# A change to a kernel

A Trainium2 kernel in raw Bass. Each change is traced through the code before it is run; then its result is given, and at the end why.

## The inputs

From the reference program:

~~~python
kernel_name = 'mk_hybrid_d1_jaxref_r4_739cc8'
~~~

The reference program's inputs, by name, type and shape:

~~~text
L0_attn_a_x: float32 [8, 512, 256]
L0_attn_a_attn_W: float32 [256, 512]
L0_attn_a_attn_b: float32 [512]
L0_attn_a_freq_W: float32 [512, 64]
L0_attn_a_freq_b: float32 [64]
L0_attn_a_out_W: float32 [128, 256]
L0_attn_a_out_b: float32 [256]
L0_attn_a_proj_W: float32 [256, 256]
L0_attn_a_proj_b: float32 [256]
L0_attn_a_identity: float32 [256]
L0_attn_b_Wq: float32 [256, 256]
L0_attn_b_Wk: float32 [256, 256]
L0_attn_b_Wv: float32 [256, 256]
L0_attn_b_Wo: float32 [256, 256]
L0_attn_b_gamma: float32 [16]
L0_attn_b_beta: float32 [16]
L0_ffn_Wg: float32 [256, 1024]
L0_ffn_bg: float32 [1024]
L0_ffn_Wu: float32 [256, 1024]
L0_ffn_bu: float32 [1024]
L0_ffn_Wd: float32 [1024, 256]
L0_ffn_bd: float32 [256]
L0_ffn_Wq: float32 [256, 512]
L0_ffn_keys: float32 [4, 64, 2, 64]
L0_ffn_down_embed: float32 [1024, 256]
L0_ffn_up_embed: float32 [1024, 256]
~~~

## The kernel

This version passes the check below. Parts that the changes do not touch are left out, as marked.

~~~python
from contextlib import ExitStack
import math
import concourse.bass as bass
from concourse import mybir
F32 = mybir.dt.float32
F32R = mybir.dt.float32r
BF16 = mybir.dt.bfloat16
U16 = mybir.dt.uint16
I16 = mybir.dt.int16
I32 = mybir.dt.int32
ACT = mybir.ActivationFunctionType
ALU = mybir.AluOpType
AX = mybir.AxisListType
P = 128
B, T, C = 8, 512, 256
KC = C // P
TJ = T // P
# ... lines 18 to 22 left out
DCD, NEXP, H, NKEYS, KPH = 1024, 1024, 4, 64, 8
# ... lines 24 to 29 left out
HEADS, FEAT = 16, 16
HEAD_ROWS = 32
# ... lines 32 to 39 left out
START = 1
# ... lines 41 to 82 left out
def setup(nc, w, io, sem):
    with ExitStack() as ctx:
        def tmp(name, shape, dt=F32):
            return ctx.enter_context(nc.sbuf_tensor(name, shape, dt))
# ... lines 87 to 131 left out
        for j in range(P // HEAD_ROWS):
            rows = slice(HEAD_ROWS * j, HEAD_ROWS * j + FEAT)
# ... lines 134 to 142 left out
        def turned(src, dst):
# ... lines 144 to 175 left out
        for q in range(2):
            for h in range(H):
                rows = slice(q * NKEYS, (q + 1) * NKEYS)
# ... lines 179 to 183 left out
        with nc.Block() as block:
# ... lines 185 to 209 left out
            def _(pool):
                pool.memset(w.gamma[:], 0.0)
                pool.memset(w.beta[:], 0.0).then_inc(features_cleared, 1)
                pool.memset(w.ident[:], 0.0).then_inc(steps, 1)
# ... lines 214 to 218 left out
                pool.memset(w.first_ones[:, T:2 * T], 0.0).then_inc(bias_cleared, 1)
# ... lines 220 to 235 left out
                for h in range(H):
                    rows = w.sel[32 * h:32 * h + 32]
# ... lines 238 to 247 left out
            def _(pe):
                pe.wait_ge(loaded, 16 * len(loads))
                pe.wait_ge(ident_ready, 1)
                for n, (products, m, dst, scale) in enumerate(jobs):
# ... lines 252 to 255 left out
                    if products[0][1] is None:
                        pe.transpose(out, products[0][0], w.ident[:]).then_inc(job_done, 1)
# ... lines 258 to 265 left out
            def _(act):
                act.wait_ge(steps, 4 + 2 * H)
                act.activation(w.selb[:], w.sel[:], ACT.Copy)
                for split, whole, made in ((w.deT, deT, transposes), (w.wsim, wsim, len(jobs))):
                    act.wait_ge(job_out, made)
                    act.activation(split[:, 0], whole[:], ACT.Copy).then_inc(upper_made, 1)
            @block.vector
            def _(dve):
# ... lines 274 to 287 left out
                dve.tensor_scalar(brow[0:1, f0 + NF:f0 + 2 * NF], fq_row[:], 1.0 / TURN, 0.25,
                                  ALU.mult, ALU.add).then_inc(chain, 1)
# ... lines 290 to 303 left out
def add_bias(pe, w, out, name, g, times=1):
    a, b = BIAS[name]
    rows = slice(32 * g, 32 * g + 32)
    parts = spread(w.bias3[rows, a:b], 1, times) if times > 1 else w.bias3[rows, a:b]
    return pe.matmul(out, w.ones3[rows, :], parts, start=True, stop=True)
def scan_attention(nc, w, sem):
    with ExitStack() as ctx:
        def tmp(name, shape, dt=F32):
            return [ctx.enter_context(nc.sbuf_tensor(f"{name}{lane}", shape, dt)) for lane in range(2)]
# ... lines 313 to 316 left out
        xn = tmp("a_xn", [P, TJ, C])
# ... lines 318 to 321 left out
        whole, turns, wave = tmp("a_whole", [P, T]), tmp("a_turns", [P, T]), tmp("a_wave", [P, T])
        pause, idle = tmp("a_pause", [P, 1]), tmp("a_idle", [P, 1])
        peak, scale = tmp("a_peak", [P, TJ]), tmp("a_scale", [P, TJ, 2])
        S = w.scan_signals
# ... lines 326 to 333 left out
        with nc.Block() as block:
            @block.vector
            def _(dve):
# ... lines 337 to 347 left out
                def normalise(r):
                    for l in range(2):
                        dve.wait_ge(S.rstd_ready, nth(r, 1, 0, l) + START)
                        for j in range(TJ):
                            dve.tensor_scalar(xn[l][:, j, :], w.x[:, bass.ds(r * 2 * TJ + l * TJ + j, 1), :],
                                              mv[l][:, j, 0:1], rstd[l][:, j:j + 1],
                                              ALU.subtract, ALU.mult).then_inc(S.xn_ready, 1)
                def a_round(i, last):
# ... lines 356 to 358 left out
                    for s in range(NS):
# ... lines 360 to 363 left out
                        for l in range(2):
# ... lines 365 to 370 left out
                            dve.tensor_scalar(peak[l][:], peak[l][:], 1e-6, None, ALU.add).then_inc(S.peak_eps, 1)
# ... lines 372 to 377 left out
                            else:
                                dve.wait_ge(S.v_ready, nth(i, 1, 0, l) + START)
                                for j in range(TJ):
                                    dve.scalar_tensor_tensor(out=y[l][:, j, :], in0=zb[l][:, j * C:(j + 1) * C],
                                                             scalar=scale[l][:, j, 0:1], in1=v[l][:, j, :],
                                                             op0=ALU.mult, op1=ALU.mult).then_inc(S.y_ready, 1)
# ... lines 384 to 387 left out
                    for l in range(2):
                        dve.wait_ge(S.proj_psum, nth(i, 1, 0, l) + START)
                        xs = w.x[:, bass.ds((i * 2 + l) * TJ, TJ), :].rearrange("p j c -> p (j c)")
                        dve.tensor_tensor(xs, zb[l][:], xs, ALU.add).then_inc(S.x_added, 1)
# ... lines 392 to 397 left out
            def _(pool):
                with pool.Fori(0, ROUNDS) as i:
                    for l in range(2):
                        pool.wait_ge(S.mv_ready, i * (2 * TJ) + (l + 1) * TJ + START)
                        pool.wait_ge(S.xn_ready, i * (2 * TJ) + START)
                        pool.tensor_tensor(rstd[l][:], mv[l][:, :, 1], w.eps[:, 0:TJ], ALU.add).then_inc(S.var_eps, 1)
# ... lines 404 to 407 left out
            def _(pe):
# ... lines 409 to 428 left out
                with pe.Fori(0, ROUNDS) as i:
                    for l in range(2):
                        pe.wait_ge(S.xn_ready, i * (2 * TJ) + (l + 1) * TJ + START)
                        pe.wait_ge(S.x_added, i * 2 + START)
                        turn_to(l, xn[l], zb[l]).then_inc(S.xT_psum, 1)
# ... lines 434 to 466 left out
                    for l in range(2):
                        pe.wait_ge(S.y_ready, i * (2 * TJ) + (l + 1) * TJ + START)
# ... lines 469 to 475 left out
            def _(act):
                with act.Fori(0, ROUNDS) as i:
                    act.activation(idle[0][:], w.eps[:, 0:1], ACT.Sin)
                    for l in range(2):
                        act.wait_ge(S.xT_psum, nth(i, 1, 0, l) + START)
                        act.activation(xT[l][:].rearrange("p k t -> p (k t)"), zb[l][:], ACT.Copy).then_inc(S.xT_ready, 1)
                    for l in range(2):
                        act.wait_ge(S.z_psum, halves(i, 0, l, 1) + START)
                        act.activation(v[l][:].rearrange("p j c -> p (j c)"), zb[l][:], ACT.Copy).then_inc(S.v_ready, 1)
                    for s in range(NS):
                        for l in range(2):
                            act.wait_ge(S.f_psum, nth(i, NS, s, l) + START)
                            act.activation(whole[l][:], fb[l][:], ACT.Copy, bias=MAGIC).then_inc(S.whole_ready, 1)
# ... lines 489 to 491 left out
                    for l in range(2):
                        act.wait_ge(S.y_psum, nth(i, 1, 0, l) + START)
                        act.activation(xT[l][:].rearrange("p k t -> p (k t)"), zb[l][:], ACT.Copy).then_inc(S.xT_ready, 1)
def experts_ffn(nc, w, io, sem, tag):
    with ExitStack() as ctx:
        def tmp(name, shape, dt=F32):
            return ctx.enter_context(nc.sbuf_tensor(f"{tag}_{name}", shape, dt))
# ... lines 499 to 508 left out
        xn = tmp("xn", [P, TJ, C])
# ... lines 510 to 515 left out
        hT = tmp("hT", [P, 2, KC, T], F32R)
# ... lines 517 to 540 left out
        S = w.ffn_signals[tag]
        ROUNDS = B
        RANK_STEPS = 44
        readers = {"x": "both", "m": "act", "r": "act", "g": "both", "d": "both", "s": "act", "z": "dve",
                   "o": "dve", "S": "act", "R": "dve"}
        prepare = [("x", 0), ("m", 0), ("m", 1)]
# ... lines 547 to 550 left out
        after = order.index(("R", 2 * TURN_X_IN + 1)) + 1
        each = order[:after] + prepare[:1] + order[after:] + prepare[1:]
        assert len(each) % 3 == 0
        steady = Turns(each, readers, prepare, each, S)
        final = Turns(order, readers, prepare, each, S)
        start = Turns(prepare, readers, [], [], S)
        def wide(turns, name):
            return two[turns.place(name)]
# ... lines 559 to 567 left out
        with nc.Block() as block:
# ... lines 569 to 574 left out
            def _(dve):
                dve.memset(over_cols[:], 0.0)
                def moments(r, tiles):
                    for j in tiles:
                        dve.bn_stats(stats[:, j, :], w.x[:, bass.ds(r * TJ + j, 1), :]).then_inc(S.stats_ready, 1)
# ... lines 580 to 583 left out
                def rest_of_hT(i, turns):
                    dve.wait_ge(*turns.act_has_read(i, ("x", 0)))
                    dve.tensor_tensor(hT[:, 1].rearrange("p k t -> p (k t)"), wide(turns, ("x", 0))[:],
                                      hT[:, 0].rearrange("p k t -> p (k t)").bitcast(F32), ALU.subtract
                                      ).then_inc(S.dve_read, 1)
                def add_x(r):
                    dve.wait_ge(S.mix_used, r * FC + FC + START)
                    xs = w.x[:, bass.ds(r * TJ, TJ), :].rearrange("p j c -> p (j c)")
                    dve.tensor_tensor(xs, acc[:], xs, ALU.add).then_inc(S.x_added, 1)
                def a_round(i, turns, first, last):
# ... lines 594 to 602 left out
                    def highest(t):
                        if t % 2 == 0:
                            dve.wait_ge(S.sim_first, i * 2 + t // 2 + 1 + START)
                        else:
                            dve.wait_ge(*steady.act_has_read(i - 1, ("m", t // 2)))
# ... lines 608 to 641 left out
                    def gated(f):
# ... lines 643 to 645 left out
                        dve.scalar_tensor_tensor(out=gated_at[f], in0=wide(turns, ("g", f))[:, T:2 * T],
                                                 scalar=w.bu[:, f:f + 1], in1=gate[:, f % 2, :],
                                                 op0=ALU.add, op1=ALU.mult).then_inc(S.dve_read, 1)
# ... lines 649 to 698 left out
                    link("rows", dve.tensor_tensor(row_sum, row_sum, expo[:, 0], ALU.mult))
# ... lines 700 to 702 left out
                    dve.tensor_reduce(total[:], row_sum, AX.X, ALU.add).then_inc(S.total_ready, 1)
# ... lines 704 to 736 left out
                    dve.wait_ge(*turns.filled(i, ("d", 0)))
                    codes = wide(turns, ("d", 0))[:].bitcast(I16).rearrange("p (q t) -> p q t", t=T)
                    dve.tensor_scalar(digitsT[:, 2:4, :], codes[:, 2:4, :], 1.0 / 2048, None, ALU.mult
                                      ).then_inc(S.dve_read, 1)
                    dve.wait_ge(*turns.filled(i, ("z", 0)))
                    dve.tensor_copy(scoreT[:, 2:4, :].rearrange("p q t -> p (q t)"), wide(turns, ("z", 0))[:]
                                    ).then_inc(S.dve_read, 1)
# ... lines 744 to 746 left out
                    def mix(c):
                        both = pairs[c % 2]
                        dve.wait_ge(S.heads_added, i * FC + c + 1 + START)
                        dve.tensor_tensor(both[:, 0, :], both[:, 0, :], both[:, 1, :], ALU.add).then_inc(S.mix_step, 1)
# ... lines 751 to 762 left out
                    for u in range(UNITS):
# ... lines 764 to 766 left out
                        dve.wait_ge(*turns.filled(i, ("R", u)))
                        dve.scalar_tensor_tensor(out=two_heads, in0=wide(turns, ("R", u))[:], scalar=PICKED_ABOVE,
                                                 in1=two_heads, op0=ALU.is_gt, op1=ALU.mult).then_inc(S.dve_read, 1)
                        if u == UNITS - 2:
                            last_rows = E[96:P, c % 2, 0]
                            dve.wait_ge(*turns.filled(i, ("o", 0)))
                            dve.wait_ge(*turns.dve_has_read(i, ("R", u)))
                            dve.tensor_tensor(last_rows, wide(turns, ("o", 0))[96:P, 0:T], last_rows, ALU.add
                                              ).then_inc(S.dve_read, 1)
# ... lines 776 to 793 left out
            def _(pool):
                def deviations(r):
                    pool.wait_ge(S.xn_ready, r * TJ + START)
                    pool.wait_ge(S.mv_ready, r * TJ + TJ + START)
                    pool.tensor_tensor(rstd[:], mv[:, :, 1], w.eps[:, 0:TJ], ALU.add).then_inc(S.var_eps, 1)
# ... lines 799 to 814 left out
            def _(pe):
                def claim(i, turns, name):
                    for wait in turns.free(i, name):
                        pe.wait_ge(*wait)
                    return wide(turns, name)
# ... lines 820 to 824 left out
                def turn_x(i, turns, r):
# ... lines 826 to 831 left out
                    mm.then_inc(S.filled, 1)
                def similarities(i, turns, n):
# ... lines 834 to 837 left out
                    for t in (2 * n, 2 * n + 1):
                        mm = three_products(out[:, (t % 2) * 512:(t % 2 + 1) * 512],
                                            lambda a, k: hT[:, a, k, t * P:(t + 1) * P], lambda a, k: w.wsim[:, a, k, :])
                        mm.then_inc(S.filled if t % 2 else S.sim_half, 1)
                def a_round(i, turns, last):
                    def reaches(n):
# ... lines 844 to 848 left out
                        mm.then_inc(S.filled, 1)
                    def gates(f):
# ... lines 851 to 854 left out
                        mm.then_inc(S.filled, 1)
                    def mlp_out(f):
                        pe.wait_ge(*turns.dve_has_read(i, ("g", f)))
                        for j in range(TJ):
                            mm = pe.matmul(acc[:, j * C:(j + 1) * C], gated_at[f][:, j * P:(j + 1) * P], w.wd[:, f, :],
# ... lines 860 to 877 left out
                    out = claim(i, turns, ("d", 0))[:].bitcast(BF16)
                    for q in range(LQ):
                        for t in range(TJ):
                            mm = pe.transpose(out[:, q * T + t * P:q * T + (t + 1) * P],
                                              digits[:, q, t].rearrange("p h r -> p (h r)"), w.identb[:])
                    mm.then_inc(S.filled, 1)
                    for q in range(LQ):
# ... lines 885 to 888 left out
                        if q % 2 == 0:
                            out = claim(i, turns, ("sz"[q // 2], 0))
                        for t in range(TJ):
                            at = q % 2 * T + t * P
                            mm = pe.transpose(out[:, at:at + P], scores[:, q, t].rearrange("p h r -> p (h r)"), w.ident[:])
                        if q % 2:
                            mm.then_inc(S.filled, 1)
                    mlp_out(RAMP_OUT[1])
                    def experts(c):
                        pe.wait_ge(S.mix_ready, i * FC + c + 1 + START)
                        for j in range(TJ):
                            mm = pe.matmul(acc[:, j * C:(j + 1) * C], mixed[c % 2][:, j * P:(j + 1) * P],
                                           w.ue[:, c, :], start=False, stop=True, skip_group_check=True)
                        mm.then_inc(S.mix_used, 1)
                    def fill(name, stationary, moving):
                        u = name[1]
                        lq, hh = u // 4, u // 2 % 2
                        out = claim(i, turns, name)
                        for h in (u % 2 * 2, u % 2 * 2 + 1):
                            rows = slice(32 * h, 32 * h + 32)
                            mm = pe.matmul(out[:, (h % 2) * T:(h % 2 + 1) * T],
                                           stationary[rows, hh].rearrange("r a l -> r (a l)"), moving[rows, lq, :],
                                           start=True, stop=True)
                        mm.then_inc(S.filled, 1)
                    pe.wait_ge(*turns.act_has_read(i, ("s", 0)))
                    pe.wait_ge(*turns.act_has_read(i, ("d", 0)))
                    for c in range(FC):
# ... lines 916 to 924 left out
                        if c == FC - 1:
                            out = claim(i, turns, ("o", 0))
                            for t in range(TJ):
                                mm = pe.matmul(out[96:P, t * P:(t + 1) * P], over_cols[:, t, :], w.ident[:],
                                               start=True, stop=True)
                            mm.then_inc(S.filled, 1)
# ... lines 931 to 947 left out
                with pe.Fori(0, ROUNDS - 1) as i:
                    a_round(i, steady, last=False)
                a_round(ROUNDS - 1, final, last=True)
            @block.scalar
            def _(act):
                def normalise(r):
                    act.wait_ge(S.shift_ready, r + 1 + START)
                    for j in range(TJ):
                        act.activation(xn[:, j, :], w.x[:, bass.ds(r * TJ + j, 1), :], ACT.Identity,
                                       bias=shift[:, j:j + 1], scale=rstd[:, j:j + 1]).then_inc(S.xn_ready, 1)
                def upper_of_hT(i, turns):
                    act.wait_ge(*turns.filled(i, ("x", 0)))
                    act.activation(hT[:, 0].rearrange("p k t -> p (k t)"), wide(turns, ("x", 0))[:], ACT.Copy
                                   ).then_inc(S.act_read, 1)
                def copy_sims(i, turns, r):
                    act.activation(idle[:, 0:1], w.eps[:, 0:1], ACT.Silu)
                    for t in range(TJ):
# ... lines 965 to 967 left out
                        else:
                            act.wait_ge(*turns.filled(i, name))
                        act.activation(sim_row[:, t * 512:(t + 1) * 512],
                                       wide(turns, name)[:, t % 2 * 512:(t % 2 + 1) * 512], ACT.Copy
                                       ).then_inc(S.act_read if t % 2 else S.sim_first, 1)
                def lower_scores(i, t):
                    if t % 2 == 0:
                        act.wait_ge(S.sim_first, i * 2 + t // 2 + 1 + START)
                    else:
                        act.wait_ge(*steady.act_has_read(i - 1, ("m", t // 2)))
                    act.activation(scores[:, :, t, :, NHI:].rearrange("p q h l -> p h q l"),
                                   sim[:, t, 1].rearrange("p h (q l) -> p h q l", l=NHI), ACT.Copy
                                   ).then_inc(S.lo_scores, 1)
                def a_round(i, turns, last):
                    act.wait_ge(S.mix_ready, i * FC + START)
                    def reaches(n):
                        act.wait_ge(*turns.filled(i, ("r", n)))
                        act.activation(reach[:, 2 * n:2 * n + 2, :].rearrange("p c t -> p (c t)"),
                                       wide(turns, ("r", n))[:], ACT.Silu).then_inc(S.act_read, 1)
                    def gates(f):
                        act.wait_ge(*turns.filled(i, ("g", f)))
                        if f >= 2:
                            act.wait_ge(*turns.dve_has_read(i, ("g", f - 2)))
                        act.activation(gate[:, f % 2, :], wide(turns, ("g", f))[:, 0:T], ACT.Silu, bias=w.bg[:, f:f + 1]
                                       ).then_inc(S.act_read, 1)
# ... lines 993 to 1006 left out
                    act.wait_ge(*turns.filled(i, ("d", 0)))
                    codes = wide(turns, ("d", 0))[:].bitcast(I16).rearrange("p (q t) -> p q t", t=T)
                    act.activation(digitsT[:, 0:2, :], codes[:, 0:2, :], ACT.Copy, scale=1.0 / 2048
                                   ).then_inc(S.act_read, 1)
                    act.wait_ge(*turns.filled(i, ("s", 0)))
                    act.activation(scoreT[:, 0:2, :].rearrange("p q t -> p (q t)"), wide(turns, ("s", 0))[:], ACT.Copy
                                   ).then_inc(S.act_read, 1)
                    for u in range(UNITS):
                        c, p = u // 2, u % 2
                        act.wait_ge(*turns.filled(i, ("S", u)))
                        if c >= 2 and p == 0:
                            act.wait_ge(S.heads_added, i * FC + c - 1 + START)
                        act.activation(E[:, c % 2, 2 * p:2 * p + 2].rearrange("p h t -> p (h t)"),
                                       wide(turns, ("S", u))[:], ACT.Exp).then_inc(S.act_read, 1)
                        if u == 2 * TURN_X_IN - 3 and not last:
                            normalise(i + 1)
# ... lines 1023 to 1026 left out
                normalise(0)
                upper_of_hT(0, start)
                copy_sims(0, start, 0)
                for weights, whole, loaded in zip(wgu, whole_gu, weights_loaded):
                    act.wait_ge(loaded, 16)
                    act.activation(weights[:, 0].rearrange("p k n -> p (k n)"), whole, ACT.Copy).then_inc(upper_made, 1)
                with act.Fori(0, ROUNDS - 1) as i:
                    a_round(i, steady, last=False)
                a_round(ROUNDS - 1, final, last=True)
class Turns:
    def __init__(self, order, readers, before, each, S):
        self.order, self.reader = order, readers
        self.before, self.each = before, each
        self.S = S
    def _count(self, names, engine):
        return len([n for n in names if self.reader[n[0]] in (engine, "both")])
    def place(self, name):
        return (len(self.before) + self.order.index(name)) % 3
    def filled(self, i, name):
        return self.S.filled, i * len(self.each) + len(self.before) + self.order.index(name) + 1 + START
    def read(self, i, name):
        [wait] = self._read_to(i, self.order.index(name))
        return wait
    def act_has_read(self, i, name):
# ... lines 1051 to 1056 stand in the diff
        waits = []
        past = self.each if self.each else self.order
        reader = self.reader[(self.order if at >= 0 else past)[at][0]]
        for engine, signal in (("act", self.S.act_read), ("dve", self.S.dve_read)):
            if reader in (engine, "both"):
                extra = (self._count(self.order[:at + 1], engine) if at >= 0
                         else -self._count(past[len(past) + at + 1:], engine))
                waits.append((signal, i * self._count(self.each, engine) + self._count(self.before, engine)
                              + extra + START))
        return waits
    def free(self, i, name):
        at = self.order.index(name) - 3
        return [] if at < 0 and not self.before else self._read_to(i, at)
def linear_attention(nc, w, sem):
    with ExitStack() as ctx:
        def tmp(name, shape, dt=F32):
            return ctx.enter_context(nc.sbuf_tensor(f"b_{name}", shape, dt))
        def psum(name, n):
            return ctx.enter_context(nc.psum_tensor(f"b_{name}", [P, n], F32))
        QH = 4
        GROUPS = HEADS // QH
        UNITS = 3 * GROUPS
# ... lines 1079 to 1081 left out
        T_FROM = 7
        VW = 2 * FEAT
# ... lines 1084 to 1087 left out
        xn = tmp("xn", [P, TJ, C])
        hT = tmp("hT", [P, KC, T])
        qk_rows = tmp("qk", [P, TJ, NG, HEAD_ROWS])
        qk = qk_rows[:, :, :, 0:FEAT]
        var, rms, step = tmp("var", [P, TJ * NG]), tmp("rms", [P, TJ * NG]), tmp("step", [P, TJ * NG])
        mean = tmp("mean", [P, KC, NG])
        squares = tmp("squares", [P, 2, NG, FEAT])
        qkT = [tmp(f"qkT{n}", [P, 2 * GROUPS, T]) for n in range(2)]
# ... lines 1096 to 1101 stand in the diff
        readers = {"s": "act", "t": "act", "x": "act", "v": "dve", "o": "act", "p": "dve"}
# ... lines 1103 to 1116 stand in the diff
            @block.vector
            def _(dve):
                def moments(r):
                    for j in range(TJ):
                        dve.bn_stats(stats[:, j, :], w.x[:, bass.ds(r * TJ + j, 1), :]).then_inc(S.stats_ready, 1)
                    dve.wait_ge(S.stats_ready, r * TJ + TJ + START)
                    dve.memset(pause[:], 0.0)
                    for j in range(TJ):
                        dve.bn_aggr(mv[:, j, :], stats[:, j, :]).then_inc(S.mv_ready, 1)
                def normalise(r):
                    dve.wait_ge(S.rstd_ready, r + 1 + START)
                    for j in range(TJ):
                        dve.tensor_scalar(xn[:, j, :], w.x[:, bass.ds(r * TJ + j, 1), :], mv[:, j, 0:1],
                                          rstd[:, j:j + 1], ALU.subtract, ALU.mult).then_inc(S.xn_ready, 1)
                def variance(r, t):
                    dve.wait_ge(S.squared, r * TJ + t + 1 + START)
                    dve.tensor_reduce(var[:, t * NG:(t + 1) * NG], squares[:, t % 2], AX.X, ALU.add
                                      ).then_inc(S.var_ready, 1)
                def head_deviations(r, p):
# ... lines 1136 to 1139 left out
                    dve.tensor_scalar(v, v, LN_EPS, None, ALU.add).then_inc(S.rms_step, 1)
# ... lines 1141 to 1146 left out
                    dve.scalar_tensor_tensor(out=y, in0=z, scalar=1.5, in1=y, op0=ALU.add, op1=ALU.mult
                                             ).then_inc(S.rms_step, 1)
                    dve.wait_ge(S.rms_step, at + 5)
                    for t in (2 * p, 2 * p + 1):
                        dve.tensor_tensor(qk[:, t], qk[:, t], spread(rms[:, t * NG:(t + 1) * NG], 2, FEAT), ALU.mult
                                          ).then_inc(S.scaled, 1)
                def values(i, turns):
                    for n in range(2):
                        dve.wait_ge(*turns.filled(i, ("v", n)))
                        dve.tensor_copy(va[:, 2 * n:2 * n + 2, :, 0:FEAT], wide(turns, ("v", n))[:, 0:2 * C].rearrange(
                            "p (t h f) -> p t h f", t=2, f=FEAT)).then_inc(S.dve_read, 1)
                def take_outputs(i, g):
                    dve.wait_ge(S.y_psum, i * UNITS + 3 * g + 3 + START)
                    dve.tensor_copy(y_heads[:], yT[:]).then_inc(S.y_copied, 1)
                def divide(i, g):
                    dve.wait_ge(S.y_turned, i * GROUPS + g + 1 + START)
                    y = aux[:].rearrange("p (t h f) -> p t h f", t=TJ, f=VW)
                    dve.tensor_scalar(den[:], y[:, :, :, FEAT], 1e-5, None, ALU.add).then_inc(S.den_step, 1)
# ... lines 1165 to 1176 stand in the diff
                        for _, at in BLOCKS[k]:
# ... lines 1178 to 1188 stand in the diff
                                variance(i + 1, u - 3)
                            if u in (5, 7):
                                head_deviations(i + 1, (u - 5) // 2)
# ... lines 1192 to 1203 stand in the diff
                dve.wait_ge(centred, 1)
                dve.scalar_tensor_tensor(out=rows, in0=spread(mean[:], 3, FEAT), scalar=-1.0 / FEAT, in1=rows,
                                         op0=ALU.mult, op1=ALU.add).then_inc(centred, 1)
                normalise(0)
                dve.wait_ge(S.xn_ready, TJ + START)
                moments(1)
                for t in range(TJ):
                    variance(0, t)
                head_deviations(0, 0)
# ... lines 1213 to 1222 stand in the diff
                    pool.wait_ge(S.xn_ready, r * TJ + START)
                    pool.wait_ge(S.mv_ready, r * TJ + TJ + START)
                    pool.tensor_tensor(rstd[:], mv[:, :, 1], w.eps[:, 0:TJ], ALU.add).then_inc(S.var_eps, 1)
                    pool.wait_ge(S.var_eps, r + 1 + START)
                    pool.tensor_tensor(rstd[:], rstd[:], w.minus_half[:, 0:TJ], ALU.pow).then_inc(S.rstd_ready, 1)
                pool.memset(qk_rows[:, :, :, FEAT:HEAD_ROWS], 0.0).then_inc(padded, 1)
                pool.memset(va[:], 1.0).then_inc(consts, 1)
                deviations(0)
                with pool.Fori(0, B - 1) as r:
                    deviations(r + 1)
            @block.tensor
            def _(pe):
                def claim(i, turns, name):
# ... lines 1236 to 1250 stand in the diff
                                       start=(k == 0), stop=(k == KC - 1))
                    mm.then_inc(S.qk_psum, 1)
                def turn_features(i, turns, r, t):
                    out = claim(i, turns, turned[t])
                    pe.wait_ge(S.scaled, r * TJ + t + 1 + START)
                    for n in range(2 * GROUPS):
                        mm = pe.transpose(out[:, n * P:(n + 1) * P],
                                          qk_rows[:, t, n * QH:(n + 1) * QH].rearrange("p h f -> p (h f)"), w.ident[:])
                    mm.then_inc(S.filled, 1)
                def values(i, turns):
                    for n in range(2):
                        out = claim(i, turns, ("v", n))
                        for t in range(2 * n, 2 * n + 2):
                            for k in range(KC):
                                mm = pe.matmul(out[:, t % 2 * C:(t % 2 + 1) * C], hT[:, k, t * P:(t + 1) * P], w.wvb[:, k, :],
                                               start=(k == 0), stop=(k == KC - 1))
                        mm.then_inc(S.filled, 1)
                def scores(i, turns, n, side):
# ... lines 1269 to 1275 stand in the diff
                            rows = slice(HEAD_ROWS * (2 * q + j), HEAD_ROWS * (2 * q + j + 1))
                            mm = pe.matmul(out[:, j * 512 + at:j * 512 + at + T - kb * P],
                                           qkT[side][rows, GROUPS + g, kb * P:(kb + 1) * P], qkT[side][rows, g, kb * P:T],
                                           start=(b == 0), stop=True, skip_group_check=(b > 0))
                    mm.then_inc(S.filled, 1)
                def outputs(i, u):
                    g, k = u // 3, u % 3
                    pe.wait_ge(S.masked, i * UNITS + u + 1 + START)
                    if k == 0:
                        pe.wait_ge(S.y_copied, i * GROUPS + g + START)
                    for kb, at in BLOCKS[k]:
                        for j in range(QH):
                            mm = pe.matmul(yT[32 * j:32 * j + 32, kb * P:T], va[:, kb, QH * g + j, :],
                                           U[k][:, j, at:at + T - kb * P], start=(kb == 0), stop=True,
                                           skip_group_check=(kb > 0))
                    mm.then_inc(S.y_psum, 1)
                def turn_outputs(i, g):
                    pe.wait_ge(S.y_copied, i * GROUPS + g + 1 + START)
# ... lines 1294 to 1311 stand in the diff
                        for n in (2 * u + 3, 2 * u + 4):
                            if n < 2 * UNITS:
                                scores(i, turns, n, side)
                        if T_FROM <= u < T_FROM + TJ and not last:
                            turn_features(i, turns, i + 1, u - T_FROM)
# ... lines 1317 to 1324 stand in the diff
                            pe.wait_ge(S.y_ready, i * GROUPS + u // 3 - 1 + START)
                            turn_outputs(i, u // 3 - 1)
                        if 2 <= u < 2 + TJ and not last:
                            if u == 2:
                                pe.wait_ge(*turns.read(i, ("x", 0)))
# ... lines 1330 to 1339 stand in the diff
                pe.wait_ge(centred, 2)
                for t in range(TJ):
                    if t >= 1:
                        pe.wait_ge(S.qk_ready, t + START)
                    queries_keys(0, t)
# ... lines 1345 to 1360 stand in the diff
                    act.wait_ge(S.var_ready, r * TJ + max(t - 1, 0) + START)
                    act.activation(squares[:, t % 2].rearrange("p g f -> p (g f)"), aux[:], ACT.Square, scale=0.25
                                   ).then_inc(S.squared, 1)
                    act.activation(qk[:, t], aux[:].rearrange("p (g f) -> p g f", f=FEAT), ACT.Copy).then_inc(S.qk_ready, 1)
                def turned_features(i, turns, t, side):
                    act.wait_ge(*turns.filled(i, turned[t]))
                    act.activation(qkT[side][:, :, t * P:(t + 1) * P],
                                   wide(turns, turned[t])[:].rearrange("p (n c) -> p n c", c=P), ACT.Identity,
                                   bias=w.beta[:], scale=w.gamma[:]).then_inc(S.act_read, 1)
                def head_root(r, p):
                    act.wait_ge(S.var_ready, r * TJ + 2 * p + 2 + START)
# ... lines 1372 to 1381 stand in the diff
                            act.activation(U[k][:, 2 * q:2 * q + 2, :], wide(turns, ("s", 2 * u + q))[:].rearrange(
# ... lines 1383 to 1409 stand in the diff
            return ctx.enter_context(nc.sbuf_tensor(name, shape, dt))
        def sem(name):
            return ctx.enter_context(nc.semaphore(name))
        w = Named()
        w.x = sb("x", [P, B * TJ, C])
        w.ident, w.identb, w.tri = sb("ident", [P, P]), sb("identb", [P, P], BF16), sb("tri", [P, P])
        w.ones3, w.first_ones = sb("ones3", [ROWS, P], BF16), sb("first_ones", [32, 2 * T], BF16)
# ... lines 1417 to 1420 left out
        w.wd, w.ue = sb("wd", [P, FC, C]), sb("ue", [P, FC, C])
        w.deT, w.wsim = sb("deT", [P, 2, KC, NEXP], F32R), sb("wsim", [P, 2, KC, 2 * H * NKEYS], F32R)
        w.bg, w.bu = sb("bg", [P, FC]), sb("bu", [P, FC])
        w.wqk, w.wvb, w.wo = sb("wqk", [P, KC, 2 * C]), sb("wvb", [P, KC, C]), sb("wo", [P, KC, C])
# ... lines 1425 to 1429 left out
        w.x_loaded = [sem(f"x_loaded{b}") for b in range(B)]
        w.ue_loaded = sem("ue_loaded")
        with ExitStack() as scan_ctx:
            def scan_sb(name, shape):
                return scan_ctx.enter_context(nc.sbuf_tensor(name, shape, F32))
            w.wv, w.gq, w.wproj = scan_sb("wv", [P, KC, C]), scan_sb("gq", [P, KC, P]), scan_sb("wproj", [P, KC, C])
            w.wz, w.gz = scan_sb("wz", [P, C]), scan_sb("gz", [P, P])
# ... lines 1437 to 1445 left out
        with nc.Block() as block:
            @block.sync
            def _(sp):
                for b in range(B):
                    sp.dma_start(io.out[b].rearrange("(j p) c -> p j c", p=P),
                                 w.x[:, b * TJ:(b + 1) * TJ, :]).then_inc(out_stored, 16)
                sp.wait_ge(out_stored, 16 * B)
# ... lines 1453 to 1487 left out
def kernel(**inputs):
# ... lines 1489 to 1497 left out
    out = nc.dram_tensor("out_x", (B, T, C), F32, kind="ExternalOutput").ap()
    program(nc, arguments(args, out))
    return _run(nc, [arrays], core_ids=[0]).results[0]["out_x"]
~~~

## The check

Each version is built for the chip and then run in the instruction-level simulator with its race detector on. The run must end, and the outputs must be finite and agree with the reference within bounds. A version can fail by a data race, a semaphore race, a deadlock, NaN or inf, wrong values, a read of memory that it has not written, or a refusal by the build. The simulator fills memory that was never written with NaN and refuses most reads of bytes that still belong to an earlier tile.

## Change 1, to the kernel above

~~~diff
--- before.py
+++ after.py
@@ -1051,6 +1051,8 @@
         return self._read_to(i, self.order.index(name))[0]
     def dve_has_read(self, i, name):
         return self._read_to(i, self.order.index(name))[-1]
+    def act_read_past(self, i):
+        return self.S.act_read, i * self._count(self.each, "act") + self._count(self.before, "act") + START
     def all_read(self, i, name):
         return self._read_to(i, self.order.index(name))
     def _read_to(self, i, at):
@@ -1096,6 +1098,7 @@
         va = tmp("va", [P, TJ, HEADS, VW])
         U = [tmp(f"U{k}", [P, QH, WIDTH[k]]) for k in range(3)]
         y_heads = tmp("y_heads", [P, T])
+        y_all, oT = tmp("y_all", [P, TJ, C]), tmp("oT", [P, KC, T])
         den, inv = tmp("den", [P, TJ, QH]), tmp("inv", [P, TJ, QH])
         S = w.attn_signals
         consts, centred, padded = sem("b_consts"), sem("b_centred"), sem("b_padded")
@@ -1103,14 +1106,17 @@
         turned, v = [("t", t) for t in range(TJ)], [("v", n) for n in range(2)]
         prepare = [("x", 0)] + turned + v
         s = [("s", n) for n in range(2 * UNITS)]
-        each = s[0:5] + [("x", 0)] + s[5:2 * T_FROM + 5]
+        late = [("o", 0), ("p", 0)]
+        each = s[0:7] + [("x", 0)] + s[7:9] + late[:1] + s[9:13] + late[1:] + s[13:2 * T_FROM + 5]
         for t in range(TJ):
             each += turned[t:t + 1] + s[2 * (T_FROM + t) + 5:2 * (T_FROM + t) + 7]
-        each += v + [("o", 0), ("p", 0)]
+        each += v
         assert len(each) % 3 == 0 and len(each) == 2 * UNITS + 9
         start = Turns(prepare, readers, [], [], S)
-        steady = Turns(each, readers, prepare, each, S)
-        final = Turns(s + [("o", 0), ("p", 0)], readers, prepare, each, S)
+        opening = Turns([n for n in each if n not in late], readers, prepare, each, S)
+        past_opening = turned + v[:1]
+        steady = Turns(each, readers, past_opening, each, S)
+        final = Turns([n for n in each if n in s + late] + [("o", 1), ("p", 1)], readers, past_opening, each, S)
         def wide(turns, name):
             return two[turns.place(name)]
         with nc.Block() as block:
@@ -1165,12 +1171,14 @@
                     dve.wait_ge(S.den_step, i * (2 * GROUPS) + 2 * g + 1 + START)
                     dve.reciprocal(inv[:], den[:]).then_inc(S.den_step, 1)
                     dve.wait_ge(S.den_step, i * (2 * GROUPS) + 2 * g + 2 + START)
-                    out = xn[:].rearrange("p t (h f) -> p t h f", f=FEAT)[:, :, QH * g:QH * (g + 1), :]
+                    out = y_all[:].rearrange("p t (h f) -> p t h f", f=FEAT)[:, :, QH * g:QH * (g + 1), :]
                     dve.tensor_tensor(out, y[:, :, :, 0:FEAT], spread(inv[:], 3, FEAT), ALU.mult
                                       ).then_inc(S.y_ready, 1)
-                def a_batch(i, turns, last, moments_ahead):
-                    if not last:
-                        normalise(i + 1)
+                def add_x(i, turns, n, r):
+                    dve.wait_ge(*turns.filled(i, ("p", n)))
+                    xs = w.x[:, bass.ds(r * TJ, TJ), :].rearrange("p j c -> p (j c)")
+                    dve.tensor_tensor(xs, wide(turns, ("p", n))[:], xs, ALU.add).then_inc(S.dve_read, 1)
+                def a_batch(i, turns, first, last, moments_ahead):
                     for u in range(UNITS):
                         g, k = u // 3, u % 3
                         dve.wait_ge(*turns.read(i, ("s", 2 * u + 1)))
@@ -1178,11 +1186,17 @@
                             diagonal = U[k][:, :, at:at + P]
                             mask = dve.tensor_tensor(diagonal, diagonal, spread(w.tri[:], 1, QH), ALU.mult)
                         mask.then_inc(S.masked, 1)
+                        if u == 0 and not first:
+                            divide(i - 1, GROUPS - 1)
+                        if u == 0 and not last:
+                            normalise(i + 1)
+                        if u == 5 and not first:
+                            add_x(i, turns, 0, i - 1)
                         if k == 0 and g >= 1:
                             take_outputs(i, g - 1)
                         if k == 1 and g >= 1:
-                            if g == 1 and not last:
-                                dve.wait_ge(*turns.filled(i, ("x", 0)))
+                            if g == 1 and not first:
+                                dve.wait_ge(*turns.filled(i, ("o", 0)))
                             divide(i, g - 1)
                         if not last:
                             if 3 <= u < 3 + TJ:
@@ -1192,12 +1206,8 @@
                     take_outputs(i, GROUPS - 1)
                     if not last:
                         values(i, turns)
-                    divide(i, GROUPS - 1)
                     if moments_ahead:
                         moments(i + 2)
-                    dve.wait_ge(*turns.filled(i, ("p", 0)))
-                    xs = w.x[:, bass.ds(i * TJ, TJ), :].rearrange("p j c -> p (j c)")
-                    dve.tensor_tensor(xs, wide(turns, ("p", 0))[:], xs, ALU.add).then_inc(S.dve_read, 1)
                 moments(0)
                 rows = w.wqk[:].rearrange("p k (g f) -> p k g f", f=FEAT)
                 dve.tensor_reduce(mean[:], rows, AX.X, ALU.add).then_inc(centred, 1)
@@ -1213,10 +1223,13 @@
                 head_deviations(0, 1)
                 dve.wait_ge(consts, 1)
                 values(0, start)
-                with dve.Fori(0, B - 2) as i:
-                    a_batch(i, steady, last=False, moments_ahead=True)
-                a_batch(B - 2, steady, last=False, moments_ahead=False)
-                a_batch(B - 1, final, last=True, moments_ahead=False)
+                a_batch(0, opening, first=True, last=False, moments_ahead=True)
+                with dve.Fori(1, B - 2) as i:
+                    a_batch(i, steady, first=False, last=False, moments_ahead=True)
+                a_batch(B - 2, steady, first=False, last=False, moments_ahead=False)
+                a_batch(B - 1, final, first=False, last=True, moments_ahead=False)
+                divide(B - 1, GROUPS - 1)
+                add_x(B - 1, final, 1, B - 1)
             @block.gpsimd
             def _(pool):
                 def deviations(r):
@@ -1236,15 +1249,15 @@
                     for wait in turns.free(i, name):
                         pe.wait_ge(*wait)
                     return wide(turns, name)
-                def turn(out):
+                def turn(out, rows):
                     for k in range(KC):
                         for j in range(TJ):
                             mm = pe.transpose(out[:, k * T + j * P:k * T + (j + 1) * P],
-                                              xn[:, j, k * P:(k + 1) * P], w.ident[:])
+                                              rows[:, j, k * P:(k + 1) * P], w.ident[:])
                     mm.then_inc(S.filled, 1)
                 def turn_x(i, turns, r):
                     pe.wait_ge(S.xn_ready, r * TJ + TJ + START)
-                    turn(claim(i, turns, ("x", 0)))
+                    turn(claim(i, turns, ("x", 0)), xn)
                 def queries_keys(r, t):
                     for k in range(KC):
                         mm = pe.matmul(aux[:], hT[:, k, t * P:(t + 1) * P], w.wqk[:, k, :],
@@ -1269,7 +1282,7 @@
                     u, q = n // 2, n % 2
                     g, k = u // 3, u % 3
                     if n == 0:
-                        pe.wait_ge(S.act_read, i * ACT_READS + 1 + TJ + START)
+                        pe.wait_ge(*turns.act_read_past(i))
                     out = claim(i, turns, ("s", n))
                     for b, (kb, at) in enumerate(BLOCKS[k]):
                         for j in range(2):
@@ -1294,18 +1307,19 @@
                     for t in range(TJ):
                         mm = pe.transpose(aux[:, t * P:(t + 1) * P], y_heads[:, t * P:(t + 1) * P], w.ident[:])
                     mm.then_inc(S.y_turned, 1)
-                def project(i, turns):
-                    out = claim(i, turns, ("o", 0))
-                    pe.wait_ge(S.y_ready, i * GROUPS + GROUPS + START)
-                    turn(out)
-                    out = claim(i, turns, ("p", 0))
-                    pe.wait_ge(*turns.read(i, ("o", 0)))
+                def turn_all(i, turns, n, r):
+                    out = claim(i, turns, ("o", n))
+                    pe.wait_ge(S.y_ready, r * GROUPS + GROUPS + START)
+                    turn(out, y_all)
+                def project(i, turns, n):
+                    out = claim(i, turns, ("p", n))
+                    pe.wait_ge(*turns.read(i, ("o", n)))
                     for j in range(TJ):
                         for k in range(KC):
-                            mm = pe.matmul(out[:, j * C:(j + 1) * C], hT[:, k, j * P:(j + 1) * P], w.wo[:, k, :],
+                            mm = pe.matmul(out[:, j * C:(j + 1) * C], oT[:, k, j * P:(j + 1) * P], w.wo[:, k, :],
                                            start=(k == 0), stop=(k == KC - 1))
                     mm.then_inc(S.filled, 1)
-                def a_batch(i, turns, side, last):
+                def a_batch(i, turns, side, first, last):
                     for n in range(3):
                         scores(i, turns, n, side)
                     for u in range(UNITS):
@@ -1317,8 +1331,15 @@
                         if u == UNITS - 1 and not last:
                             values(i, turns)
                         outputs(i, u)
-                        if u == 0 and not last:
+                        if u == 0 and not first:
+                            pe.wait_ge(S.y_ready, i * GROUPS - 1 + START)
+                            turn_outputs(i - 1, GROUPS - 1)
+                        if u == 1 and not last:
                             turn_x(i, turns, i + 1)
+                        if u == 2 and not first:
+                            turn_all(i, turns, 0, i - 1)
+                        if u == 4 and not first:
+                            project(i, turns, 0)
                         if u % 3 == 0 and u > 0:
                             if not last:
                                 pe.wait_ge(S.qk_ready, i * TJ + TJ + (1, TJ, TJ)[u // 3 - 1] + START)
@@ -1330,10 +1351,6 @@
                             pe.wait_ge(S.qk_ready, i * TJ + TJ + u - 2 + START)
                             pe.wait_ge(S.y_ready, i * GROUPS + (0 if u == 2 else 1) + START)
                             queries_keys(i + 1, u - 2)
-                    pe.wait_ge(S.y_ready, i * GROUPS + GROUPS - 1 + START)
-                    turn_outputs(i, GROUPS - 1)
-                    project(i, turns)
-                ACT_READS = len([n for n in each if readers[n[0]] == "act"])
                 pe.wait_ge(padded, 1)
                 turn_x(0, start, 0)
                 pe.wait_ge(*start.read(0, ("x", 0)))
@@ -1345,16 +1362,22 @@
                 for t in range(TJ):
                     turn_features(0, start, 0, t)
                 values(0, start)
-                with pe.Fori(0, B // 2 - 1) as n:
-                    a_batch(n * 2, steady, 0, last=False)
-                    a_batch(n * 2 + 1, steady, 1, last=False)
-                a_batch(B - 2, steady, 0, last=False)
-                a_batch(B - 1, final, 1, last=True)
+                a_batch(0, opening, 0, first=True, last=False)
+                a_batch(1, steady, 1, first=False, last=False)
+                with pe.Fori(1, B // 2 - 1) as n:
+                    a_batch(n * 2, steady, 0, first=False, last=False)
+                    a_batch(n * 2 + 1, steady, 1, first=False, last=False)
+                a_batch(B - 2, steady, 0, first=False, last=False)
+                a_batch(B - 1, final, 1, first=False, last=True)
+                pe.wait_ge(S.y_ready, B * GROUPS - 1 + START)
+                turn_outputs(B - 1, GROUPS - 1)
+                turn_all(B - 1, final, 1, B - 1)
+                project(B - 1, final, 1)
             @block.scalar
             def _(act):
-                def to_hT(i, turns, name):
+                def copy_turned(i, turns, name, rows):
                     act.wait_ge(*turns.filled(i, name))
-                    act.activation(hT[:].rearrange("p k t -> p (k t)"), wide(turns, name)[:], ACT.Copy
+                    act.activation(rows[:].rearrange("p k t -> p (k t)"), wide(turns, name)[:], ACT.Copy
                                    ).then_inc(S.act_read, 1)
                 def take_qk(r, t):
                     act.wait_ge(S.qk_psum, r * TJ + t + 1 + START)
@@ -1372,10 +1395,10 @@
                     two_tiles = slice(p * 2 * NG, (p + 1) * 2 * NG)
                     act.activation(rms[:, two_tiles], var[:, two_tiles], ACT.Sqrt, bias=w.eps[:, 0:1]
                                    ).then_inc(S.head_dev, 1)
-                def a_batch(i, turns, side, last):
+                def a_batch(i, turns, side, first, last):
                     for u in range(UNITS):
                         g, k = u // 3, u % 3
-                        if u >= 3:
+                        if u >= 3 or not first:
                             act.wait_ge(S.y_psum, i * UNITS + u - 2 + START)
                         for q in range(2):
                             act.wait_ge(*turns.filled(i, ("s", 2 * u + q)))
@@ -1383,27 +1406,31 @@
                                 "p (h c) -> p h c", c=512)[:, :, 0:WIDTH[k]], ACT.Square, scale=0.25
                                 ).then_inc(S.act_read, 1)
                             if u == 2 and q == 0 and not last:
-                                to_hT(i, turns, ("x", 0))
+                                copy_turned(i, turns, ("x", 0), hT)
+                            if u == 3 and q == 0 and not first:
+                                copy_turned(i, turns, ("o", 0), oT)
                             if u in (5, 7) and q == 0 and not last:
                                 head_root(i + 1, (u - 5) // 2)
                             if (u, q) in T_READ and not last:
                                 turned_features(i, turns, T_READ.index((u, q)), 1 - side)
                         if 3 <= u < 3 + TJ and not last:
                             take_qk(i + 1, u - 3)
-                    to_hT(i, turns, ("o", 0))
                 T_READ = [(T_FROM + 2, 0), (T_FROM + 3, 0), (T_FROM + 4, 0), (T_FROM + 4, 1)]
-                to_hT(0, start, ("x", 0))
+                copy_turned(0, start, ("x", 0), hT)
                 for t in range(TJ):
                     take_qk(0, t)
                 head_root(0, 0)
                 head_root(0, 1)
                 for t in range(TJ):
                     turned_features(0, start, t, 0)
-                with act.Fori(0, B // 2 - 1) as n:
-                    a_batch(n * 2, steady, 0, last=False)
-                    a_batch(n * 2 + 1, steady, 1, last=False)
-                a_batch(B - 2, steady, 0, last=False)
-                a_batch(B - 1, final, 1, last=True)
+                a_batch(0, opening, 0, first=True, last=False)
+                a_batch(1, steady, 1, first=False, last=False)
+                with act.Fori(1, B // 2 - 1) as n:
+                    a_batch(n * 2, steady, 0, first=False, last=False)
+                    a_batch(n * 2 + 1, steady, 1, first=False, last=False)
+                a_batch(B - 2, steady, 0, first=False, last=False)
+                a_batch(B - 1, final, 1, first=False, last=True)
+                copy_turned(B - 1, final, ("o", 1), oT)
 def program(nc, io, phases=("a", "f1", "b", "f2")):
     with ExitStack() as ctx:
         def sb(name, shape, dt=F32):
~~~

### Trace

1. The diff, hunk by hunk:
 - `Turns`: adds `act_read_past`, a wait on `S.act_read`.
 - SBUF: adds `y_all` [P,4,256] and `oT` [P,2,512], both F32.
 - Orders: `each` is rearranged. `opening`, `steady` (before = `past_opening`) and `final` (ending `("o",1),("p",1)`) are built. This moves the slots of `two` and the counts of `filled`, `act_read` and `dve_read`.
 - DVE: `divide` writes `y_all`; the last divide and `add_x` move into the next batch; `normalise` moves after mask 0; batch 0 and a tail are peeled.
 - PE: `turn(out, rows)`; `scores` n=0 uses `act_read_past`; `turn_x` moves from u=0 to u=1; `turn_all` is at u=2 and `project` at u=4 of the next batch, reading `oT`; peeling and a tail.
 - ACT: `copy_turned` replaces `to_hT`, with x still at (u=2,q=0) and o at (u=3,q=0); the y_psum wait also covers u<3 when not first; peeling and a tail.

2. Positions in `each`, with 24 s names: s0..s6 at 0..6, x at 7, s7 and s8 at 8 and 9, o at 10, s9..s12 at 11..14, p at 15, s13..s18 at 16..21, t0 at 22, s19 and s20 at 23 and 24, t1 at 25, s21 and s22 at 26 and 27, t2 at 28, s23 at 29, t3 at 30, v0 and v1 at 31 and 32. The length is 33, equal to 2*12+9 and divisible by 3, so the assert holds.

3. Do the three bases join up? Fills: prepare 7 plus opening 31 gives 38, and steady at i=1 starts from 33+5=38. ACT: 5+29=34 against 30+4=34. DVE: 2+2=4 against 3+1=4. The slot of the next fill is 38%3=2, and `place` gives 5%3=2. At i=7 `final` uses the same bases. For at<0, `past = self.each` ends t3, v0, v1, as do `prepare` and `opening`. The bases close.

4. Does `act_read_past` ask for the right number? At i=0 it is 0+5, which equals the old `1 + TJ`. At i=1 it is 34, all ACT reads of prepare and batch 0. Closed.

5. PE fill order in `opening`. Before the unit loop come s0, s1, s2. Then `for n in (2 * u + 3, 2 * u + 4)` gives s3, s4 at u=0 and s5, s6 at u=1, followed by `outputs` and `turn_x` under `if u == 1 and not last`. So x comes after s6, at position 7. At u=2 come s7 and s8, then in steady batches `turn_all`, so o is at 10. At u=4, after s11 and s12, `project` gives p at 15. Fill order agrees with `each`.

6. ACT read order. `_read_to` turns a name into a count of ACT reads in list order, so ACT must read in that order. T_READ: t0 at (9,0) follows s18, t1 at (10,0) follows s20, t2 at (11,0) follows s22, t3 at (11,1) follows s23. These agree with the list.
 For x the line is `if u == 2 and q == 0 and not last:` with `copy_turned(i, turns, ("x", 0), hT)`. That follows the read of s4, since 2u+q=4. Actual order: s0..s4, x, s5, s6. The list has s0..s6, x. The old list had `s[0:5] + [("x", 0)]`, which matched; the new one does not. For o, (3,0) follows s6 while the list puts it after s8. Does a count now pass too early?

7. Numbers in batch 0 (START left aside). The ACT base is 5. After s4 the signal is 10. ACT then waits for `filled` of x. Can that be met without s5 being read? PE claims s5 at list position 5, needing s2 read; s6 needs s3; x needs s4. All are done. `outputs` 0 and 1 need `masked` 1 and 2; DVE gets these from reads of s1 and s3, with `normalise(1)` between, which depends only on `rstd_ready`. So x is filled, ACT copies it, and `act_read` becomes 11 while s5 is unread.

8. PE at u=2 calls `scores` for s7, list position 8. `free` takes at=5, s5, and the wait is `act_read` >= 5+6=11. The x copy meets it. Slots: s5 is in (7+5)%3=0, and s7 is in (7+8)%3=0. PE may therefore write s7 into the PSUM tensor from which ACT is about to read s5. No other wait in this claim names the s5 read: the list has reader "act" for s, so only `S.act_read` is returned. The n==0 wait does not apply. After x, PE's next loop work is these scores, with T_FROM=7 and the `values` branch not active.
 Does ACT finish s5 first by engine order? ACT is FIFO within its queue, but the PE is a separate engine and only a semaphore orders it. ACT issues the s5 activation just as the PE is released. The Trainium skill's page on PSUM says TensorE writing and ScalarE reading one bank and quadrant at once raises a collision.

9. Second place, DVE at u=2: `dve.wait_ge(*turns.read(i, ("s", 2 * u + 1)))` is for s5, again 11. DVE then masks `U[k][:, :, at:at + P]` over all four heads of U[2], while ACT for s5 writes `U[k][:, 2 * q:2 * q + 2, :]` with q=1. Read and write of the same SBUF bytes are unordered. s8 is similarly released by 12, which the s5 read supplies although s6 is unread.

10. Could a deadlock stop the kernel first? In steady batches PE at u=0 waits `y_ready` for 4i-1, supplied by divide(i-1,2), then turns the outputs, and DVE divides after mask 0. x then arrives. o needs a count of 8 for the slot of x, and ACT has 8 after s0..s4, x, s5, s6. PE at u=2 needs masked 3, which DVE supplies early. ACT at (3,0) then gets o. No cycle is visible, so no hang comes ahead of the race.

11. New buffers. `y_all` is written by four divides before `turn_all` waits `r * GROUPS + GROUPS`. The next write is divide(i,0) at u=4, behind `filled` of o. `oT` is written by ACT before `project` waits `read` of o. In the list that count is 10 (s0..s8 and x before it, minus nothing).

12. Correction to step 11: the ACT names up to o are s0..s8, x, o, so the count is 11. With o read ninth by ACT, 11 is late rather than early, and `oT` is safe. The same goes for `hT`, where `read` of x asks 8 and x was sixth. The additions are 8 KiB per partition; a total cannot be formed from the printed lines.

13. Tail: `divide(B - 1, 3)` waits for `y_turned`, PE's `turn_all` waits `y_ready` 32, ACT copies to `oT`, PE projects, and `add_x` follows. No cycle is seen.

14. Weighing: list order and ACT read order disagree for x in every batch except the last, and for o in every batch except the first. The earliest consequence is in batch 0: s7's matmul is unordered against ACT's s5 read, and mask 2 is unordered against ACT's s5 write. Both follow from counts and not from a rare schedule, and the detector runs before values are compared. The forecast is a data race.

Verdict before the run: it fails with a data race (chance of passing: 3 in 100).

### Result

The version failed with a data race.

~~~text
RaceCondition: Single-core race (core 0)
READ(b_U2) without proper synchronization with prior op WRITE(b_U2) which is Activation instruction #575, but this READ is only synchronized with Activation instructions through #574.
Prior Instruction I-7736 : ACT Activation wait:S[b_filled]>=14 out=[dt.float32@b_U2_set+768:[[1536, 128], [1, 768]]] in=[dt.float32@b_two0_set:[[1024, 128], [512, 2], [1, 384]], 0, 0.25, 0] func=ActivationFunctionType.Square  update:S[b_act_read]++1
Current Instruction I-5071 : DVE TensorTensor wait:S[b_act_read]>=12 out=[dt.float32@b_U2_set:[[1536, 128], [384, 4], [1, 128]]] in=[dt.float32@b_U2_set:[[1536, 128], [384, 4], [1, 128]], dt.float32@tri_set:[[128, 128], [0, 4], [1, 128]]] op=AluOpType.mult 
~~~

## Trying a fix

Step 9 found it. With `START` 1, `b_filled`>=14 is s5 of batch 0, whose ACT write `b_U2` races mask 2. The mask's `b_act_read`>=12 is step 6's early x copy. ACT must follow the list: x after s6, o after s8.

~~~diff
--- before.py
+++ after.py
@@ -1406,7 +1406,7 @@
                                 "p (h c) -> p h c", c=512)[:, :, 0:WIDTH[k]], ACT.Square, scale=0.25
                                 ).then_inc(S.act_read, 1)
-                            if u == 2 and q == 0 and not last:
+                            if u == 3 and q == 0 and not last:
                                 copy_turned(i, turns, ("x", 0), hT)
-                            if u == 3 and q == 0 and not first:
+                            if u == 4 and q == 0 and not first:
                                 copy_turned(i, turns, ("o", 0), oT)
                             if u in (5, 7) and q == 0 and not last:
~~~

ACT now reads s6, x, s7, s8, o, s9, as listed, so every `act_read` count names its read, in `opening` and `final` too. The later reads could deadlock, but x is filled at PE's u=1 and o at u=2, before s9. The claim of p needs s10, which ACT reads without needing p. No cycle appears in the printed lines; a second race that the first hid is the remaining risk. Chance of passing: 88 in 100.

The patched version passed the check.

The pass bears out step 9's fault and the forecast that no second race or deadlock shows in the simulator; the patched version was not run on a chip. The patch cures the fault and keeps the whole change. It gives up an early place in ACT's stream: x now follows s6 instead of s4, and o follows s8 instead of s6. The two edits were tested only together.

## Why change 1 failed

The deciding rule comes from `Turns`: a count proves a named read only if that read stands no later in ACT's order than in the list. Before the change the two orders agreed at x, since the list had `s[0:5] + [("x", 0)]` and ACT copied x after s4. After it, s5 stands sixth in the list and seventh in ACT's order.

A chip would be exposed too (not run): engines synchronise only through semaphores, and the Trainium skill's PSUM page says that a matmul write colliding with a ScalarE read spoils data.

The trace in hindsight. The forecast of a data race was right. Steps 6, 7 and 9 decide it and hold: the order mismatch, the counts, and the pair that the message reports.

Step 11 is false where it says "In the list that count is 10": the value is 11, as step 12 corrects.

The result settles that no hang precedes the race. The s7 overwrite of step 8, and s8 released while s6 is unread in step 9, are not in the message. The patched version has neither, because ACT now reads in list order; the o mismatch of step 6 is gone as well.

To carry over. When a schedule list converts names into counts on one shared semaphore, and a change moves an entry or a consumer, write out each engine's actual order beside the list and test the first count where they part.
